# Rework of the routed-expert start-up: tile loads split over two queues, earlier W1 staging on the Vector engine, and Tensor engine warm-up before the expert loop

A Trainium2 kernel in raw Bass, reviewed for correctness before it was run.

## The reference

~~~python
import numpy as np
import jax
import jax.numpy as jnp
def _softmax(x, axis=-1):
    return jax.nn.softmax(x, axis=axis)
def _gelu(x):
    return jax.nn.gelu(x, approximate=True)
def _silu(x):
    return jax.nn.silu(x)
def _sigmoid(x):
    return jax.nn.sigmoid(x)
def _layernorm(x, axis=-1, eps=1e-05):
    m = jnp.mean(x, axis=axis, keepdims=True)
    v = jnp.var(x, axis=axis, keepdims=True)
    return (x - m) / jnp.sqrt(v + eps)
def _scatter_add(tgt, idx, src, axis=0):
    return tgt.at[idx].add(src)
def _segment_sum(src, seg, n):
    return jax.ops.segment_sum(src, seg, n)
kernel_name = 'mk_seq_preln_d1_jaxref_r8_d2c7a4'
def setup_inputs(seed: int=0):
    np.random.seed(seed)
    _w = jnp.asarray
    def _L0_attn_setup():
        import jax, jax.numpy as jnp
        import numpy as np
        key = jax.random.key(seed)
        kx, kt = jax.random.split(key)
        b, n, d = (4, 512, 128)
        x = jax.random.normal(kx, (b, n, d), dtype=jnp.float32)
        t = jax.random.normal(kt, (n, d), dtype=jnp.float32)
        return {'x': x, 't': t}
    _L0_attn_in = _L0_attn_setup()
    def _L0_ffn_setup():
        import jax, jax.numpy as jnp
        import numpy as np
        D = 128
        N_EXP = 8
        TOP_K = 1
        key = jax.random.key(seed)
        ks = jax.random.split(key, 7)
        s = 0.02
        return {'x': jax.random.normal(ks[0], (4, 256, D), jnp.float32), 'gate_w': jax.random.normal(ks[1], (D, N_EXP), jnp.float32) * s, 'gate_b': jnp.zeros((N_EXP,), jnp.float32), 'w1': jax.random.normal(ks[2], (N_EXP, D, 4 * D), jnp.float32) * s, 'b1': jnp.zeros((N_EXP, 4 * D), jnp.float32), 'w2': jax.random.normal(ks[3], (N_EXP, 4 * D, D), jnp.float32) * s, 'b2': jnp.zeros((N_EXP, D), jnp.float32)}
    _L0_ffn_in = _L0_ffn_setup()
    _d = {'L0_attn_x': _L0_attn_in['x'], 'L0_attn_t': _L0_attn_in['t'], 'L0_ffn_gate_w': _L0_ffn_in['gate_w'], 'L0_ffn_gate_b': _L0_ffn_in['gate_b'], 'L0_ffn_w1': _L0_ffn_in['w1'], 'L0_ffn_b1': _L0_ffn_in['b1'], 'L0_ffn_w2': _L0_ffn_in['w2'], 'L0_ffn_b2': _L0_ffn_in['b2']}
    _x0 = _d['L0_attn_x']
    _d['L0_attn_x'] = jax.random.normal(jax.random.fold_in(jax.random.key(seed), 1), (4, 512, 128), dtype=_x0.dtype)
    del _x0
    return _d
def reference(L0_attn_x, L0_attn_t, L0_ffn_gate_w, L0_ffn_gate_b, L0_ffn_w1, L0_ffn_b1, L0_ffn_w2, L0_ffn_b2):
    def _L0_attn_ref(x, t):
        import jax, jax.numpy as jnp
        import numpy as np
        b, n, d = x.shape
        L = 2 * n
        xf = jnp.fft.rfft(x.astype(jnp.float32), n=L, axis=1)
        tf = jnp.fft.rfft(t.astype(jnp.float32), n=L, axis=0)
        y = jnp.fft.irfft(xf * tf[None], n=L, axis=1)[:, :n, :]
        return y.astype(x.dtype)
    def _L0_ffn_ref(x, gate_w, gate_b, w1, b1, w2, b2):
        import jax, jax.numpy as jnp
        import numpy as np
        D = 128
        N_EXP = 8
        TOP_K = 1
        b, s, d = x.shape
        xf = x.reshape(-1, d)
        logits = xf @ gate_w + gate_b
        pb = jax.nn.softmax(logits, axis=-1)
        _, idx = jax.lax.top_k(pb, TOP_K)
        sel = jnp.any(idx[:, :, None] == jnp.arange(N_EXP)[None, None, :], axis=1)
        weights = pb * sel
        def expert_step(acc, params):
            w1e, b1e, w2e, b2e, wgt = params
            h = jax.nn.gelu(xf @ w1e + b1e, approximate=False)
            y = h @ w2e + b2e
            return (acc + wgt[:, None] * y, None)
        out0 = jnp.zeros_like(xf)
        out, _ = jax.lax.scan(expert_step, out0, (w1, b1, w2, b2, weights.T))
        return out.reshape(b, s, d)
    x = L0_attn_x
    x = x + _L0_attn_ref(_layernorm(x, axis=-1), L0_attn_t)
    x = x + _L0_ffn_ref(_layernorm(x, axis=-1), L0_ffn_gate_w, L0_ffn_gate_b, L0_ffn_w1, L0_ffn_b1, L0_ffn_w2, L0_ffn_b2)
    return x
_drawn_inputs = setup_inputs
def setup_inputs(seed=0):
    import zlib
    import numpy as np
    out = dict(_drawn_inputs(seed))
    spreads = {'L0_ffn_gate_b': (0.0, 0.8), 'L0_ffn_b1': (0.0, 0.8), 'L0_ffn_b2': (0.0, 2.0)}
    factors = {'L0_ffn_gate_w': 8.0, 'L0_ffn_w1': 8.0, 'L0_ffn_w2': 8.0}
    for name, (base, spread) in spreads.items():
        noise = np.random.default_rng([zlib.crc32(name.encode()), seed]).standard_normal(out[name].shape)
        drawn = base * np.exp(spread * noise) if base else spread * noise
        out[name] = jnp.asarray(drawn.astype(out[name].dtype))
    for name, factor in factors.items():
        out[name] = (out[name] * factor).astype(out[name].dtype)
    return out
~~~

## The kernel before

This version passed the check below.

~~~python
from contextlib import ExitStack
import concourse.bass as bass
from concourse import mybir
P = 128
ALU = mybir.AluOpType
ACT = mybir.ActivationFunctionType
F32 = mybir.dt.float32
I32 = mybir.dt.int32
U32 = mybir.dt.uint32
AX_X = mybir.AxisListType.X
B, N, D = 4, 512, 128
BLK = 2
S = N // BLK // P
KT = N // 2 // P
G = BLK * B * S
NE = 8
FF = 512
C = FF // P
TILES = G + NE - 1
EPS = 1e-5
ROW = D + 4
RSTD, NMR, WGT, TOK = D, D + 1, D + 2, D + 3
REGION = B * N + P
BLANK = NE * REGION
HG = G // BLK
CH = BLK * S
NOB = 4
WARM = 11
ON_ACT = (2, 3, 4, 4)
ON_ACT2 = 2
M_ID, M_RANK, M_ALT, M_PICK, M_CARRY = 0, P, 2 * P, 2 * P + 2, 2 * P + 2 + NE * B
M_IOTA = M_CARRY + NE * (B + 1)
M_REG = M_IOTA + TILES * NE
M_SEED = M_REG + NE
M_COLS = M_SEED + NE
def build(nc, x, taps, gate_w, gate_b, w1, b1, w2, b2, fwd, inv, misc, tok, out):
    with ExitStack() as ctx:
        def sb(name, shape, dt=F32):
            return ctx.enter_context(nc.sbuf_tensor(name, shape, dt))
        def sem(name):
            return ctx.enter_context(nc.semaphore(name))
        x_sb = sb("x_sb", [P, BLK, B, S, D])
        xn = sb("xn", [P, BLK, S, B, D])
        t_sb = sb("t_sb", [P, BLK, S, D])
        fwd_sb = sb("fwd_sb", [P, S, KT, 2, P])
        inv_sb = sb("inv_sb", [P, KT, 2, S, P])
        misc_sb = sb("misc_sb", [P, M_COLS])
        ones_sb = sb("ones_sb", [P, P])
        tok_sb = sb("tok_sb", [P, G], I32)
        gw_sb = sb("gw_sb", [P, NE])
        gb_sb = sb("gb_sb", [P, NE])
        w1_sb = sb("w1_sb", [P, NE, FF])
        w2_sb = sb("w2_sb", [P, NE, C, D])
        b1_sb = sb("b1_sb", [P, NE, C])
        b2_sb = sb("b2_sb", [P, NE, D])
        st = sb("st", [P, G, 6])
        mv = sb("mv", [P, G, 2])
        var = sb("var", [P, G])
        half = sb("half", [P, G])
        rstd = sb("rstd", [P, G])
        nmr = sb("nmr", [P, G])
        ts = sb("ts", [P, KT, BLK, 2, D])
        k0i = sb("k0i", [P, KT, 2, D])
        t_alt = sb("t_alt", [P, KT, 3, D])
        k1r = sb("k1r", [P, KT, D])
        k1i = sb("k1i", [P, KT, 2, D])
        pr = sb("pr", [P, KT, 3, 2, 2, N])
        ya = sb("ya", [P, KT, BLK, 2, N])
        rows = sb("rows", [P, G, ROW])
        xT = sb("xT", [P, G, P])
        df, ex, sc, pos = (sb(n, [P, CH, NE, B]) for n in ("df", "ex", "sc", "pos"))
        oh = sb("oh", [P, CH + 1, NE, 1 + B])
        cum = sb("cum", [P, CH, NE, 1 + B])
        m8 = sb("m8", [P, CH, 4, B])
        free = sb("free", [P, NE])
        cnt = sb("cnt", [P, NE])
        cnti = sb("cnti", [P, 2, NE], I32)
        ends = sb("ends", [P, 3, NE])
        freei = sb("freei", [P, NE], I32)
        slot = sb("slot", [P, G], U32)
        cmp = sb("cmp", [P, 3, TILES, NE])
        ecnt = sb("ecnt", [P, 2, TILES])
        eidx = sb("eidx", [P, TILES], I32)
        tfirst = sb("tfirst", [P, TILES], I32)
        blank = sb("blank", [P, ROW])
        xs = sb("xs", [P, TILES, ROW])
        xsn = sb("xsn", [P, 4, D])
        xsT = sb("xsT", [P, 4, P])
        wst = sb("wst", [P, 4, C, P])
        hT = sb("hT", [P, 2, C, P])
        yb = sb("yb", [P, 2, D])
        ob = sb("ob", [P, NOB, D])
        ib = sb("ib", [P, NOB, 1], U32)
        warm = sb("warm", [P, 2])
        ps = ctx.enter_context(nc.psum_tensor("ps", [P, 8, 512], F32))
        scratch = nc.dram_tensor("scratch", [BLANK + P, ROW], F32)
        x_in = [[sem(f"x_in{k}{h}") for h in range(2)] for k in range(BLK)]
        t_in, fwd_in, inv_in, misc_in, tok_in = (sem(n) for n in ("t_in", "fwd_in", "inv_in", "misc_in", "tok_in"))
        gate_in, w1_in, w2_in, b1_in, b2_in = (sem(n) for n in ("gate_in", "w1_in", "w2_in", "b1_in", "b2_in"))
        dve_step = sem("dve_step")
        pool_step = sem("pool_step")
        ones_set = sem("ones_set")
        half_set = sem("half_set")
        blank_set, blank_out = sem("blank_set"), sem("blank_out")
        free_row, bn_done, seeded = sem("free_row"), sem("bn_done"), sem("seeded")
        var_done, rstd_done, nmr_done = sem("var_done"), sem("rstd_done"), sem("nmr_done")
        xn_act, xn_dve = sem("xn_act"), sem("xn_dve")
        t_spec, t_copied, k0_done, alt_done, k1_done = (sem(n) for n in ("t_spec", "t_copied", "k0_done", "alt_done", "k1_done"))
        x_spec, prods, y_conv = sem("x_spec"), sem("prods"), sem("y_conv")
        y_spec = [sem(f"y_spec{kt}") for kt in range(KT)]
        sums = sem("sums")
        tok_set = sem("tok_set")
        xt_psum, xt_done, logits = sem("xt_psum"), sem("xt_done"), sem("logits")
        df_done, ex_done, oh_done, cum_done, ranked = (sem(n) for n in ("df_done", "ex_done", "oh_done", "cum_done", "ranked"))
        free_done, blanks_out, tfirst_done = sem("free_done"), sem("blanks_out"), sem("tfirst_done")
        eidx_done, slot_done, rows_out = sem("eidx_done"), sem("slot_done"), sem("rows_out")
        xs_in = [sem(f"xs_in{n}") for n in range(TILES)]
        xsn_done, xsT_psum, xsT_done = sem("xsn_done"), sem("xsT_psum"), sem("xsT_done")
        wst_done, h_psum, h_done = sem("wst_done"), sem("h_psum"), sem("h_done")
        y_psum, yb_done, o_done = sem("y_psum"), sem("yb_done"), sem("o_done")
        o_out = [sem(f"o_out{n}") for n in range(NOB)]
        xng = xn.rearrange("p k s b d -> p (k s b) d")
        ident = misc_sb[:, M_ID:M_ID + P]
        rank_w = misc_sb[:, M_RANK:M_RANK + P]
        alt, nalt = misc_sb[:, M_ALT:M_ALT + 1], misc_sb[:, M_ALT + 1:M_ALT + 2]
        pick = misc_sb[:, M_PICK:M_PICK + NE * B]
        carry = misc_sb[:, M_CARRY:M_IOTA]
        iota = misc_sb[0:1, M_IOTA:M_REG].rearrange("p (t e) -> p t e", e=NE)
        region = misc_sb[:, M_REG:M_SEED]
        seed = misc_sb[:, M_SEED:M_COLS]
        lg_ps = [ps[:, c, 0:NE * B] for c in range(CH)]
        rank_ps = [ps[:, c, NE * B:2 * NE * B] for c in range(CH)]
        free_ps = ps[:, 0, 2 * NE * B:2 * NE * B + NE]
        def x_group(g):
            k, s, b = g // HG, g // B % S, g % B
            return x_sb[:, k, b, s, :]
        def load_groups(n):
            return [n // 2 * HG + s * B + n % 2 * 2 + b for s in range(S) for b in range(2)]
        def x_normalized(eng, n):
            eng.wait_ge(xn_act, sum(ON_ACT[:n]))
            eng.wait_ge(xn_dve, sum(4 - a for a in ON_ACT[:n]))
        def halves(a, k, h):
            return a.rearrange("p (k s h b) -> p k h s b", k=BLK, s=S, h=2)[:, k, h]
        def flat(a):
            return a.rearrange("p e g -> p (e g)")
        def by_group(a):
            return a.rearrange("p e g -> p g e")
        def all_e(a):
            return a.unsqueeze(1).to_broadcast([P, NE, B])
        def blank_tails(eng, experts):
            eng.wait_ge(free_done, 1)
            for e in experts:
                r = eng.value_load(freei[0:1, e:e + 1], min_val=0, max_val=BLANK - P)
                eng.dma_start(scratch[bass.ds(r, P), :], blank[:]).then_inc(blanks_out, 16)
        block = ctx.enter_context(nc.Block())
        @block.sync
        def _(sp):
            xv = x.rearrange("b (k p s) d -> k p b (s d)", k=BLK, s=S)
            def load_x(k, h):
                sp.dma_start(x_sb[:, k, 2 * h:2 * h + 2].rearrange("p b s d -> p b (s d)"),
                             xv[k, :, 2 * h:2 * h + 2, :]).then_inc(x_in[k][h], 16)
            load_x(0, 0)
            sp.dma_start(fwd_sb.rearrange("p a b c d -> p (a b c d)"), fwd).then_inc(fwd_in, 16)
            load_x(0, 1)
            load_x(1, 0)
            load_x(1, 1)
            sp.dma_start(inv_sb.rearrange("p a b c d -> p (a b c d)"), inv).then_inc(inv_in, 16)
            sp.dma_start(tok_sb[:], tok).then_inc(tok_in, 16)
            sp.dma_start(gw_sb[:], gate_w).then_inc(gate_in, 16)
            sp.dma_start(gb_sb[0:1, :], gate_b.partition_broadcast(1)).then_inc(gate_in, 16)
            sp.dma_start(b1_sb[:], b1.rearrange("e (p c) -> p e c", c=C)).then_inc(b1_in, 16)
            sp.dma_start(b2_sb.rearrange("p e d -> p (e d)"),
                          b2.rearrange("e d -> (e d)").partition_broadcast(P)).then_inc(b2_in, 16)
            sp.dma_start(w1_sb[:], w1.rearrange("e d f -> d e f")).then_inc(w1_in, 16)
            sp.dma_start(w2_sb.rearrange("p e c d -> p e (c d)"),
                         w2.rearrange("e (p c) d -> p e (c d)", c=C)).then_inc(w2_in, 16)
            sp.wait_ge(blank_set, 2)
            sp.dma_start(scratch[BLANK:BLANK + P, :], blank[:]).then_inc(blanks_out, 16)
            blank_tails(sp, range(0, NE, 2))
            sp.wait_ge(tfirst_done, 1)
            sp.wait_ge(blanks_out, 16 * (NE + 1))
            sp.wait_ge(rows_out, 16 * G)
            for t in range(TILES):
                r = sp.value_load(tfirst[0:1, t:t + 1], min_val=0, max_val=BLANK)
                sp.dma_start(xs[:, t, :], scratch[bass.ds(r, P), :]).then_inc(xs_in[t], 16)
        @block.scalar
        def _(act):
            act.dma_start(t_sb.rearrange("p k s d -> p k (s d)"),
                          taps.rearrange("(k p s) d -> p k (s d)", k=BLK, s=S)).then_inc(t_in, 16)
            act.dma_start(misc_sb[:], misc).then_inc(misc_in, 16)
            act.wait_ge(half_set, 1)
            nc.scalar.activation(warm[:, 1:2], half[:, 0:1], ACT.Identity)
            def normalize(src, g, scale, bias):
                nc.scalar.activation(xng[:, g, :], src, ACT.Identity, bias=bias, scale=scale).then_inc(xn_act, 1)
            for n in range(2 * BLK):
                act.wait_ge(nmr_done, n + 1)
                for g in load_groups(n)[:ON_ACT[n]]:
                    normalize(x_group(g), g, rstd[:, g:g + 1], nmr[:, g:g + 1])
                if n == 1:
                    for kt in range(KT):
                        act.wait_ge(t_spec, kt + 1)
                        nc.scalar.activation(ts[:, kt].rearrange("p k r d -> p (k r d)"), ps[:, 6 + kt, :],
                                             ACT.Copy).then_inc(t_copied, 1)
                    for kt in range(KT):
                        act.wait_ge(t_copied, kt + 1)
                        nc.scalar.activation(k0i[:, kt, 0, :], ts[:, kt, 0, 1, :], ACT.Copy, scale=-1.0).then_inc(k0_done, 1)
                        nc.scalar.activation(k0i[:, kt, 1, :], ts[:, kt, 0, 1, :], ACT.Copy).then_inc(k0_done, 1)
                    act.wait_ge(misc_in, 16)
                    for kt in range(KT):
                        nc.scalar.activation(t_alt[:, kt, 0:2, :], ts[:, kt, 0], ACT.Copy, scale=alt).then_inc(alt_done, 1)
                        nc.scalar.activation(t_alt[:, kt, 2, :], ts[:, kt, 0, 0, :], ACT.Copy, scale=nalt).then_inc(alt_done, 1)
            def gate_exp(c):
                act.wait_ge(df_done, c + 1)
                nc.scalar.activation(flat(ex[:, c]), flat(df[:, c]), ACT.Exp).then_inc(ex_done, 1)
            act.wait_ge(x_spec, 3 * BLK * KT)
            for c in range(CH):
                act.wait_ge(nmr_done, 2 * BLK + c + 1)
                for g in range(B * c, B * c + ON_ACT2):
                    normalize(rows[:, g, 0:D], g, rows[:, g, RSTD:RSTD + 1], rows[:, g, NMR:NMR + 1])
                if c >= 1:
                    gate_exp(c - 1)
                act.wait_ge(xt_psum, c + 1)
                nc.scalar.activation(xT[:, B * c:B * c + B, :].rearrange("p g d -> p (g d)"),
                                     ps[:, CH + c % 2, :], ACT.Copy).then_inc(xt_done, 1)
            gate_exp(CH - 1)
            act.wait_ge(half_set, 1)
            nc.scalar.activation(warm[:, 0:1], half[:, 0:1], ACT.Gelu)
            act.wait_ge(blank_set, 2)
            blank_tails(act, range(1, NE, 2))
            act.wait_ge(b1_in, 16)
            act.wait_ge(eidx_done, 1)
            def step(t, par):
                e = act.value_load(eidx[0:1, t:t + 1], min_val=0, max_val=NE - 1)
                act.wait_ge(h_psum, t + 1)
                if t >= 2:
                    act.wait_ge(y_psum, t - 1)
                for c in range(C):
                    last = nc.scalar.activation(hT[:, par % 2, c, :], ps[:, 2 + par % 2, c * P:(c + 1) * P], ACT.Gelu,
                                                bias=b1_sb[:, bass.ds(e, 1), c])
                last.then_inc(h_done, 1)
            for t in range(TILES):
                step(t, t % 4)
        @block.gpsimd
        def _(pool):
            nc.gpsimd.memset(ones_sb[:], 1.0).then_inc(ones_set, 1)
            nc.gpsimd.memset(half[:], -0.5).then_inc(half_set, 1)
            nc.gpsimd.memset(blank[:, 0:TOK], 0.0).then_inc(blank_set, 1)
            nc.gpsimd.memset(blank.bitcast(I32)[:, TOK:TOK + 1], B * N).then_inc(blank_set, 1)
            pool.wait_ge(half_set, 1)
            def inv_sqrt(n, r, v, w, mr):
                pool.wait_ge(var_done, n + 1)
                nc.gpsimd.tensor_tensor(r, v, w, ALU.pow).then_inc(rstd_done, 1)
                pool.wait_ge(rstd_done, n + 1)
                nc.gpsimd.tensor_tensor(mr, mr, r, ALU.mult).then_inc(nmr_done, 1)
            for n in range(2 * BLK):
                inv_sqrt(n, *(halves(a, n // 2, n % 2) for a in (rstd, var, half, nmr)))
            for kt in range(KT):
                pool.wait_ge(alt_done, 2 * kt + 2)
                nc.gpsimd.tensor_tensor(k1r[:, kt, :], ts[:, kt, 1, 0, :], t_alt[:, kt, 1, :], ALU.subtract).then_inc(k1_done, 1)
                nc.gpsimd.tensor_tensor(k1i[:, kt, 0, :], t_alt[:, kt, 2, :], ts[:, kt, 1, 1, :], ALU.subtract).then_inc(k1_done, 1)
                nc.gpsimd.tensor_tensor(k1i[:, kt, 1, :], t_alt[:, kt, 0, :], ts[:, kt, 1, 1, :], ALU.add).then_inc(k1_done, 1)
            pool.wait_ge(tok_in, 16)
            nc.gpsimd.tensor_copy(rows.bitcast(I32)[:, :, TOK], tok_sb[:]).then_inc(tok_set, 1)
            for n, (kt, term) in enumerate(((0, 0), (1, 0), (0, 1), (1, 1))):
                pool.wait_ge(prods, n + 1)
                nc.gpsimd.tensor_tensor(ya[:, kt, term], pr[:, kt, term, 0], pr[:, kt, term, 1], ALU.add
                                        ).then_inc(sums if term else y_spec[kt], 1)
            pool.wait_ge(prods, 5)
            nc.gpsimd.tensor_tensor(pr[:, 0, 2, 0], pr[:, 0, 2, 0], pr[:, 0, 2, 1], ALU.add).then_inc(sums, 1)
            RSTD_AFTER = {2: 3}
            def scatter(g):
                nc.gpsimd.indirect_dma_start(
                    out=scratch.ap(), out_offset=bass.IndirectOffsetOnAxis(ap=slot[:, g:g + 1], axis=0),
                    in_=rows[:, g, :], in_offset=None).then_inc(rows_out, 16)
            pool.wait_ge(tok_set, 1)
            def inv_sqrt_x1(c):
                g0, g1 = B * c, B * c + B
                inv_sqrt(2 * BLK + c, rows[:, g0:g1, RSTD], var[:, g0:g1], half[:, g0:g1], rows[:, g0:g1, NMR])
            pool.wait_ge(sums, 3)
            nc.gpsimd.tensor_tensor(ya[:, 0, 1], ya[:, 0, 1], pr[:, 0, 2, 0], ALU.add).then_inc(y_spec[0], 1)
            inv_sqrt_x1(0)
            inv_sqrt_x1(1)
            inv_sqrt_x1(2)
            for g in range(G):
                if g % B == 0:
                    pool.wait_ge(slot_done, g // B + 1)
                if g in RSTD_AFTER:
                    inv_sqrt_x1(RSTD_AFTER[g])
                scatter(g)
            for t in range(TILES):
                pool.wait_ge(o_done, t + 1)
                nc.gpsimd.indirect_dma_start(
                    out=out, out_offset=bass.IndirectOffsetOnAxis(ap=ib[:, t % NOB, :], axis=0),
                    in_=ob[:, t % NOB, :], in_offset=None, bounds_check=B * N - 1, oob_is_err=False
                ).then_inc(o_out[t % NOB], 16)
            for n in range(NOB):
                pool.wait_ge(o_out[n], 16 * len(range(n, TILES, NOB)))
        @block.vector
        def _(dve):
            done = [0]
            def link(ins):
                done[0] += 1
                ins.then_inc(dve_step, 1)
                dve.wait_ge(dve_step, done[0])
            def bn(groups, src):
                for g in groups:
                    last = nc.vector.bn_stats(st[:, g, :], src(g))
                return last
            def aggregate(groups, pick, mr):
                for g in groups:
                    last = nc.vector.bn_aggr(mv[:, g, :], st[:, g, :])
                link(last)
                nc.vector.tensor_scalar(mr, pick(mv[:, :, 0]), -1.0, None, ALU.mult)
                nc.vector.tensor_scalar(pick(var), pick(mv[:, :, 1]), EPS, None, ALU.add).then_inc(var_done, 1)
            def normalize(g, src, r):
                nc.vector.tensor_scalar(xng[:, g, :], src, mv[:, g, 0:1], r, ALU.subtract, ALU.mult).then_inc(xn_dve, 1)
            def stats_x(n):
                dve.wait_ge(x_in[n // 2][n % 2], 16)
                link(bn(load_groups(n), x_group))
                def pick(a):
                    return halves(a, n // 2, n % 2)
                aggregate(load_groups(n), pick, pick(nmr))
            def normalize_x(n):
                dve.wait_ge(rstd_done, n + 1)
                for g in load_groups(n)[ON_ACT[n]:]:
                    normalize(g, x_group(g), rstd[:, g:g + 1])
            stats_x(0)
            normalize_x(0)
            stats_x(1)
            stats_x(2)
            normalize_x(1)
            stats_x(3)
            def times(kt, term, b0=0, b1=B):
                if term == 2:
                    spec = ps[:, 4 + 2 * kt:6 + 2 * kt, :]
                else:
                    spec = ps[:, b0 + kt, :].rearrange("p (r n) -> p r n", r=2)
                spec = spec.rearrange("p r (b d) -> p r b d", d=D)
                re = k1r[:, kt] if term == 1 else ts[:, kt, 0, 0, :]
                im = k1i[:, kt] if term == 1 else k0i[:, kt]
                to = pr[:, kt, term, :, :, b0 * D:b1 * D].rearrange("p n r (b d) -> p n r b d", d=D)
                nc.vector.tensor_tensor(to[:, 0], spec, re.unsqueeze(1).unsqueeze(1).to_broadcast([P, 2, b1 - b0, D]), ALU.mult)
                return nc.vector.tensor_tensor(to[:, 1], spec[:, ::-1], im.unsqueeze(2).to_broadcast([P, 2, b1 - b0, D]),
                                               ALU.mult)
            dve.wait_ge(k0_done, 2 * KT)
            for h in range(2):
                for kt in range(KT):
                    dve.wait_ge(x_spec, 4 * h + 2 * kt + 2)
                    last = times(kt, 0, 2 * h, 2 * h + 2)
                    if h:
                        last.then_inc(prods, 1)
            dve.wait_ge(k1_done, 3 * KT)
            for kt in range(KT):
                times(kt, 1, 0, 2)
                times(kt, 1, 2, 4).then_inc(prods, 1)
            for kt in range(KT):
                dve.wait_ge(x_spec, 10 + 2 * kt)
                times(kt, 2).then_inc(prods, 1)
            def last_spectrum():
                dve.wait_ge(prods, 6)
                link(nc.vector.tensor_tensor(pr[:, 1, 2, 0], pr[:, 1, 2, 0], pr[:, 1, 2, 1], ALU.add))
                dve.wait_ge(sums, 2)
                nc.vector.tensor_tensor(ya[:, 1, 1], ya[:, 1, 1], pr[:, 1, 2, 0], ALU.add).then_inc(y_spec[1], 1)
            def make_x1(c):
                k, s = c // S, c % S
                dve.wait_ge(y_conv, c + 1)
                link(nc.vector.tensor_tensor(rows[:, B * c:B * c + B, 0:D], x_sb[:, k, :, s, :],
                                             ps[:, c, :].rearrange("p (b d) -> p b d", d=D), ALU.add))
                bn(range(B * c, B * c + B), lambda g: rows[:, g, 0:D]).then_inc(bn_done, 1)
            def stats_x1(c):
                g0 = B * c
                dve.wait_ge(bn_done, c + 1)
                aggregate(range(g0, g0 + B), lambda a: a[:, g0:g0 + B], rows[:, g0:g0 + B, NMR])
            def normalize_x1(c):
                dve.wait_ge(rstd_done, 2 * BLK + c + 1)
                for g in range(B * c + ON_ACT2, B * c + B):
                    normalize(g, rows[:, g, 0:D], rows[:, g, RSTD:RSTD + 1])
            def choose(c):
                lg_v = lg_ps[c].rearrange("p (e g) -> p e g", g=B)
                dve.wait_ge(logits, c + 1)
                link(nc.vector.tensor_reduce(m8[:, c, 0], by_group(lg_v), AX_X, ALU.max))
                nc.vector.tensor_tensor(df[:, c], lg_v, all_e(m8[:, c, 0]), ALU.subtract).then_inc(df_done, 1)
                dve.wait_ge(df_done, c + 1)
                link(nc.vector.scalar_tensor_tensor(flat(sc[:, c]), flat(df[:, c]), 0.0, pick, ALU.is_ge, ALU.mult))
                link(nc.vector.tensor_reduce(m8[:, c, 1], by_group(sc[:, c]), AX_X, ALU.max))
                nc.vector.tensor_tensor(oh[:, c, :, 1:], sc[:, c], all_e(m8[:, c, 1]), ALU.is_equal).then_inc(oh_done, 1)
                dve.wait_ge(oh_done, c + 1)
                dve.wait_ge(seeded, c + 1)
                nc.vector.tensor_tensor_scan(flat(cum[:, c]), carry, flat(oh[:, c]), 0.0, ALU.mult, ALU.add).then_inc(cum_done, 1)
                dve.wait_ge(cum_done, c + 1)
                nc.vector.tensor_copy(oh[:, c + 1, :, 0], cum[:, c, :, B]).then_inc(seeded, 1)
            def weigh(c):
                dve.wait_ge(ex_done, c + 1)
                link(nc.vector.tensor_reduce(m8[:, c, 2], by_group(ex[:, c]), AX_X, ALU.add))
                nc.vector.reciprocal(rows[:, B * c:B * c + B, WGT], m8[:, c, 2])
            def place(c):
                dve.wait_ge(ranked, c + 1)
                link(nc.vector.tensor_tensor(pos[:, c], rank_ps[c].rearrange("p (e g) -> p e g", g=B), oh[:, c, :, 1:], ALU.mult))
                link(nc.vector.tensor_reduce(m8[:, c, 3], by_group(pos[:, c]), AX_X, ALU.add))
                nc.vector.tensor_copy(slot[:, B * c:B * c + B], m8[:, c, 3]).then_inc(slot_done, 1)
            nc.vector.tensor_copy(oh[:, 0, :, 0], seed).then_inc(seeded, 1)
            last_spectrum()
            make_x1(0)
            stats_x1(0)
            make_x1(1)
            normalize_x1(0)
            stats_x1(1)
            make_x1(2)
            normalize_x1(1)
            stats_x1(2)
            choose(0)
            normalize_x1(2)
            weigh(0)
            place(0)
            make_x1(3)
            stats_x1(3)
            choose(1)
            normalize_x1(3)
            weigh(1)
            place(1)
            choose(2)
            weigh(2)
            place(2)
            choose(3)
            weigh(3)
            place(3)
            dve.wait_ge(free_row, 1)
            link(nc.vector.tensor_copy(free[0:1, :], free_ps[0:1, :]))
            nc.vector.tensor_copy(freei[0:1, :], free[0:1, :]).then_inc(free_done, 1)
            link(nc.vector.tensor_tensor(cnt[0:1, :], free[0:1, :], region[0:1, :], ALU.subtract))
            link(nc.vector.tensor_scalar(cnti[0:1, 0], cnt[0:1, :], float(P - 1), None, ALU.add))
            link(nc.vector.tensor_scalar(cnti[0:1, 1], cnti[0:1, 0], 7, None, ALU.logical_shift_right))
            link(nc.vector.tensor_tensor_scan(ends[0:1, 0], ones_sb[0:1, 0:NE], cnti[0:1, 1], 0.0, ALU.mult, ALU.add))
            link(nc.vector.tensor_tensor(ends[0:1, 1], ends[0:1, 0], cnti[0:1, 1], ALU.subtract))
            def per_tile(a):
                return a.unsqueeze(1).to_broadcast([1, TILES, NE])
            nc.vector.tensor_tensor(cmp[0:1, 0], per_tile(ends[0:1, 0]), iota, ALU.is_le)
            nc.vector.tensor_tensor(cmp[0:1, 1], per_tile(ends[0:1, 1]), iota, ALU.is_le)
            link(nc.vector.tensor_tensor(cmp[0:1, 2], iota, per_tile(ends[0:1, 1]), ALU.subtract))
            nc.vector.tensor_reduce(ecnt[0:1, 0], cmp[0:1, 0], AX_X, ALU.add)
            nc.vector.tensor_tensor(cmp[0:1, 1], cmp[0:1, 1], cmp[0:1, 0], ALU.subtract)
            link(nc.vector.scalar_tensor_tensor(cmp[0:1, 2], cmp[0:1, 2], float(P), per_tile(region[0:1, :]),
                                                ALU.mult, ALU.add))
            link(nc.vector.scalar_tensor_tensor(cmp[0:1, 2], cmp[0:1, 2], float(-BLANK), cmp[0:1, 1], ALU.add, ALU.mult))
            nc.vector.tensor_scalar(eidx[0:1, :], ecnt[0:1, 0], float(NE - 1), None, ALU.min).then_inc(eidx_done, 1)
            link(nc.vector.tensor_reduce(ecnt[0:1, 1], cmp[0:1, 2], AX_X, ALU.add))
            nc.vector.tensor_scalar(tfirst[0:1, :], ecnt[0:1, 1], float(BLANK), None, ALU.add).then_inc(tfirst_done, 1)
            dve.wait_ge(eidx_done, 1)
            dve.wait_ge(w1_in, 16)
            dve.wait_ge(b2_in, 16)
            expert = {}
            def finish(t, par):
                e = expert.pop(t)
                dve.wait_ge(y_psum, t + 1)
                nc.vector.tensor_tensor(yb[:, par % 2, :].unsqueeze(1), ps[:, 4 + par % 2, 0:D].unsqueeze(1),
                                        b2_sb[:, bass.ds(e, 1), :], ALU.add).then_inc(yb_done, 1)
                if t >= NOB:
                    dve.wait_ge(o_out[par], (t - par) * (16 // NOB))
                nc.vector.tensor_copy(ib[:, par, :], xs.bitcast(U32)[:, t, TOK:TOK + 1])
                dve.wait_ge(yb_done, t + 1)
                nc.vector.scalar_tensor_tensor(ob[:, par, :], yb[:, par % 2, :], xs[:, t, WGT:WGT + 1], xs[:, t, 0:D],
                                               ALU.mult, ALU.add).then_inc(o_done, 1)
            def step(t, par):
                if 0 <= t + 2 < TILES:
                    u = t + 2
                    e = expert[u] = dve.value_load(eidx[0:1, u:u + 1], min_val=0, max_val=NE - 1)
                    if u >= 4:
                        dve.wait_ge(h_psum, u - 3)
                    nc.vector.tensor_copy(wst[:, (par + 2) % 4], w1_sb[:, bass.ds(e, 1), :].rearrange("p e (q c) -> p (e c) q", c=C)
                                          ).then_inc(wst_done, 1)
                if t + 3 < TILES:
                    u = t + 3
                    dve.wait_ge(xs_in[u], 16)
                    if u >= 4:
                        dve.wait_ge(xsT_psum, u - 3)
                    nc.vector.tensor_scalar(xsn[:, u % 4, :], xs[:, u, 0:D], xs[:, u, RSTD:RSTD + 1], xs[:, u, NMR:NMR + 1],
                                            ALU.mult, ALU.add).then_inc(xsn_done, 1)
                if 0 <= t + 2 < TILES:
                    dve.wait_ge(xsT_psum, t + 3)
                    nc.vector.tensor_copy(xsT[:, (par + 2) % 4, :], ps[:, par % 2, 0:P]).then_inc(xsT_done, 1)
                if t >= 1:
                    finish(t - 1, (par - 1) % 4)
            for t in range(-3, TILES + 1):
                step(t, t % 4)
        @block.tensor
        def _(pe):
            def transform(dst, kt, ri, rhs):
                for s in range(S):
                    last = nc.tensor.matmul(dst, fwd_sb[:, s, kt, ri, :], rhs[s], start=(s == 0), stop=(s == S - 1))
                return last
            pe.wait_ge(ones_set, 1)
            for _ in range(WARM):
                nc.tensor.matmul(ps[:, 0, 0:P], ones_sb[:], ones_sb[:], start=True, stop=True)
            pe.wait_ge(fwd_in, 16)
            pe.wait_ge(t_in, 16)
            for kt in range(KT):
                for k in range(BLK):
                    for ri in range(2):
                        q = (2 * k + ri) * D
                        last = transform(ps[:, 6 + kt, q:q + D], kt, ri, [t_sb[:, k, s, :] for s in range(S)])
                last.then_inc(t_spec, 1)
            for k, b0, b1 in ((0, 0, 2), (0, 2, 4), (1, 0, 4)):
                x_normalized(pe, 2 * k + b1 // 2)
                for kt in range(KT):
                    for ri in range(2):
                        if k:
                            to = ps[:, 4 + 2 * kt + ri, :]
                        else:
                            to = ps[:, b0 + kt, ri * 2 * D:(ri + 1) * 2 * D]
                        if k and kt:
                            pe.wait_ge(t_copied, ri + 1)
                        transform(to, kt, ri, [xn[:, k, s, b0:b1, :] for s in range(S)]
                                  ).then_inc(x_spec, 1)
            def inverse(c, n):
                k, s = c // S, c % S
                kt = 1 - n if k else n
                pe.wait_ge(y_spec[kt], k + 1)
                for ri in range(2):
                    last = nc.tensor.matmul(ps[:, c, :], inv_sb[:, kt, ri, s, :], ya[:, kt, k, ri, :],
                                            start=(n == 0 and ri == 0), stop=(n == 1 and ri == 1))
                if n == 1:
                    last.then_inc(y_conv, 1)
            pe.wait_ge(inv_in, 16)
            pe.wait_ge(prods, 4)
            def transposes(c):
                pe.wait_ge(xn_act, sum(ON_ACT) + ON_ACT2 * (c + 1))
                pe.wait_ge(xn_dve, G - sum(ON_ACT) + (B - ON_ACT2) * (c + 1))
                if c >= 2:
                    pe.wait_ge(xt_done, c - 1)
                for b in range(B):
                    last = nc.tensor.transpose(ps[:, CH + c % 2, b * P:(b + 1) * P], xng[:, B * c + b, :], ident)
                last.then_inc(xt_psum, 1)
            def gate_logits(c):
                lg_v = lg_ps[c].rearrange("p (e g) -> p g e", g=B)
                nc.tensor.matmul(lg_v, ones_sb[0:1, :], gb_sb[0:1, :].unsqueeze(1).to_broadcast([1, B, NE]),
                                 start=True, stop=False)
                pe.wait_ge(xt_done, c + 1)
                for b in range(B):
                    last = nc.tensor.matmul(lg_v[:, b, :], xT[:, B * c + b, :], gw_sb[:], start=False, stop=(b == B - 1))
                last.then_inc(logits, 1)
            def keep_warm(n):
                for _ in range(n):
                    nc.tensor.matmul(ps[:, 7, 0:P], ones_sb[:], ones_sb[:], start=True, stop=True)
            def ranks(c):
                rank_v = rank_ps[c].rearrange("p (e g) -> p e g", g=B)
                pe.wait_ge(oh_done, c + 1)
                nc.tensor.matmul(rank_v, rank_w, oh[:, c, :, 1:], start=True, stop=False)
                pe.wait_ge(cum_done, c + 1)
                nc.tensor.matmul(rank_v, ones_sb[:], cum[:, c, :, 1:], start=False, stop=True).then_inc(ranked, 1)
            inverse(0, 0)
            inverse(0, 1)
            inverse(1, 0)
            inverse(1, 1)
            inverse(2, 0)
            inverse(2, 1)
            pe.wait_ge(misc_in, 16)
            pe.wait_ge(gate_in, 32)
            pe.wait_ge(prods, 6)
            transposes(0)
            inverse(3, 0)
            gate_logits(0)
            inverse(3, 1)
            transposes(1)
            ranks(0)
            gate_logits(1)
            transposes(2)
            keep_warm(9)
            ranks(1)
            gate_logits(2)
            transposes(3)
            keep_warm(6)
            ranks(2)
            gate_logits(3)
            keep_warm(6)
            ranks(3)
            nc.tensor.matmul(free_ps, ones_sb[:], cum[:, CH - 1, :, B], start=True, stop=True).then_inc(free_row, 1)
            pe.wait_ge(w2_in, 16)
            pe.wait_ge(eidx_done, 1)
            pe.wait_ge(free_done, 1)
            def step(t, par):
                if t + 2 < TILES:
                    u = t + 2
                    pe.wait_ge(xsn_done, u + 1)
                    if u >= 2:
                        pe.wait_ge(xsT_done, u - 1)
                    nc.tensor.transpose(ps[:, par % 2, 0:P], xsn[:, (par + 2) % 4, :], ident).then_inc(xsT_psum, 1)
                if 0 <= t + 1 < TILES:
                    u = t + 1
                    pe.wait_ge(xsT_done, u + 1)
                    pe.wait_ge(wst_done, u + 1)
                    if u >= 2:
                        pe.wait_ge(h_done, u - 1)
                    for c in range(C):
                        last = nc.tensor.matmul(ps[:, 3 - par % 2, c * P:(c + 1) * P], wst[:, (par + 1) % 4, c, :],
                                                xsT[:, (par + 1) % 4, :], start=True, stop=True)
                    last.then_inc(h_psum, 1)
                if t >= 0:
                    e = pe.value_load(eidx[0:1, t:t + 1], min_val=0, max_val=NE - 1)
                    pe.wait_ge(h_done, t + 1)
                    if t >= 2:
                        pe.wait_ge(yb_done, t - 1)
                    for c in range(C):
                        last = nc.tensor.matmul(ps[:, 4 + par % 2, 0:D], hT[:, par % 2, c, :], w2_sb[:, bass.ds(e, 1), c, :],
                                                start=(c == 0), stop=(c == C - 1))
                    last.then_inc(y_psum, 1)
            for t in range(-2, TILES):
                step(t, t % 4)
_INS = ['L0_attn_x', 'L0_attn_t', 'L0_ffn_gate_w', 'L0_ffn_gate_b', 'L0_ffn_w1', 'L0_ffn_b1', 'L0_ffn_w2', 'L0_ffn_b2']
def _constants(np):
    L = 2 * N // BLK
    k = np.arange(L // 2)
    n = np.arange(N // BLK)
    th = 2 * np.pi * np.outer(n, k + 0.5) / L
    f = np.stack([np.cos(th), -np.sin(th)], 1)
    fwd = f.reshape(P, S, 2, KT, P).transpose(0, 1, 3, 2, 4)
    inv = (f * (2.0 / L)).reshape(P, S, 2, KT, P).transpose(4, 3, 2, 1, 0)
    misc = np.zeros((P, M_COLS))
    misc[:, M_ID:M_ID + P] = np.eye(P)
    misc[:, M_RANK:M_RANK + P] = np.triu(np.ones((P, P)), 1) - 1
    misc[:, M_ALT] = 1 - 2 * (np.arange(P) % 2)
    misc[:, M_ALT + 1] = -misc[:, M_ALT]
    misc[:, M_PICK:M_CARRY] = np.repeat(np.arange(NE, 0, -1), B)
    misc[:, M_CARRY:M_IOTA] = np.tile(np.arange(B + 1) > 0, NE)
    misc[:, M_IOTA:M_REG] = np.repeat(np.arange(TILES), NE)
    misc[:, M_REG:M_SEED] = np.arange(NE) * REGION
    misc[:, M_SEED:] = np.arange(NE) * (REGION // P)
    kk, ss, bb = np.meshgrid(np.arange(BLK), np.arange(S), np.arange(B), indexing="ij")
    tok = (bb * N + kk * (N // BLK) + ss).reshape(1, G) + S * np.arange(P)[:, None]
    return (fwd.reshape(P, -1).astype(np.float32), inv.reshape(P, -1).astype(np.float32),
            misc.astype(np.float32), tok.astype(np.int32))
def kernel(**inputs):
    import numpy as _np
    import concourse.bacc as _bacc
    from concourse import mybir as _mybir
    from concourse.bass_utils import run_bass_kernel_spmd as _run
    nc = _bacc.Bacc("TRN2", target_bir_lowering=False, num_devices=1)
    arrays, args = {}, []
    named = [(n, _np.ascontiguousarray(inputs[n])) for n in _INS]
    named += list(zip(("fwd", "inv", "misc", "tok"), map(_np.ascontiguousarray, _constants(_np))))
    for name, a in named:
        arrays[f"in_{name}_dram"] = a
        args.append(nc.dram_tensor(f"in_{name}_dram", a.shape, _mybir.dt.from_np(a.dtype), kind="ExternalInput").ap())
    out = nc.dram_tensor("out_0_dram", (B * N, D), _mybir.dt.float32, kind="ExternalOutput").ap()
    build(nc, *args, out)
    r = _run(nc, [arrays], core_ids=[0])
    return r.results[0]["out_0_dram"].reshape(B, N, D)
~~~

## The change

The change shortens the gap between routing and the expert loop. Tile 1 of the gathered rows is loaded from the Activation queue while SP loads the other tiles. The Vector engine copies the first three W1 slices before any row tile has arrived and afterwards stays three tiles ahead. The Tensor engine waits until most of the row scatter is through and then runs sixteen filler matmuls, so that its clock is up when the expert loop begins.

~~~diff
--- before.py
+++ after.py
@@ -151,8 +151,15 @@
             eng.wait_ge(free_done, 1)
             for e in experts:
                 r = eng.value_load(freei[0:1, e:e + 1], min_val=0, max_val=BLANK - P)
                 eng.dma_start(scratch[bass.ds(r, P), :], blank[:]).then_inc(blanks_out, 16)
+        def load_tiles(eng, tiles):
+            eng.wait_ge(tfirst_done, 1)
+            eng.wait_ge(blanks_out, 16 * (NE + 1))
+            eng.wait_ge(rows_out, 16 * G)
+            for t in tiles:
+                r = eng.value_load(tfirst[0:1, t:t + 1], min_val=0, max_val=BLANK)
+                eng.dma_start(xs[:, t, :], scratch[bass.ds(r, P), :]).then_inc(xs_in[t], 16)
         block = ctx.enter_context(nc.Block())
         @block.sync
         def _(sp):
             xv = x.rearrange("b (k p s) d -> k p b (s d)", k=BLK, s=S)
@@ -176,14 +183,9 @@
                          w2.rearrange("e (p c) d -> p e (c d)", c=C)).then_inc(w2_in, 16)
             sp.wait_ge(blank_set, 2)
             sp.dma_start(scratch[BLANK:BLANK + P, :], blank[:]).then_inc(blanks_out, 16)
             blank_tails(sp, range(0, NE, 2))
-            sp.wait_ge(tfirst_done, 1)
-            sp.wait_ge(blanks_out, 16 * (NE + 1))
-            sp.wait_ge(rows_out, 16 * G)
-            for t in range(TILES):
-                r = sp.value_load(tfirst[0:1, t:t + 1], min_val=0, max_val=BLANK)
-                sp.dma_start(xs[:, t, :], scratch[bass.ds(r, P), :]).then_inc(xs_in[t], 16)
+            load_tiles(sp, [t for t in range(TILES) if t != 1])
         @block.scalar
         def _(act):
             act.dma_start(t_sb.rearrange("p k s d -> p k (s d)"),
                           taps.rearrange("(k p s) d -> p k (s d)", k=BLK, s=S)).then_inc(t_in, 16)
@@ -226,8 +228,9 @@
             act.wait_ge(half_set, 1)
             nc.scalar.activation(warm[:, 0:1], half[:, 0:1], ACT.Gelu)
             act.wait_ge(blank_set, 2)
             blank_tails(act, range(1, NE, 2))
+            load_tiles(act, [1])
             act.wait_ge(b1_in, 16)
             act.wait_ge(eidx_done, 1)
             def step(t, par):
                 e = act.value_load(eidx[0:1, t:t + 1], min_val=0, max_val=NE - 1)
@@ -459,16 +462,19 @@
                 nc.vector.tensor_copy(ib[:, par, :], xs.bitcast(U32)[:, t, TOK:TOK + 1])
                 dve.wait_ge(yb_done, t + 1)
                 nc.vector.scalar_tensor_tensor(ob[:, par, :], yb[:, par % 2, :], xs[:, t, WGT:WGT + 1], xs[:, t, 0:D],
                                                ALU.mult, ALU.add).then_inc(o_done, 1)
+            def hold_w1(u):
+                e = expert[u] = dve.value_load(eidx[0:1, u:u + 1], min_val=0, max_val=NE - 1)
+                if u >= 4:
+                    dve.wait_ge(h_psum, u - 3)
+                nc.vector.tensor_copy(wst[:, u % 4], w1_sb[:, bass.ds(e, 1), :].rearrange("p e (q c) -> p (e c) q", c=C)
+                                      ).then_inc(wst_done, 1)
+            for u in range(3):
+                hold_w1(u)
             def step(t, par):
-                if 0 <= t + 2 < TILES:
-                    u = t + 2
-                    e = expert[u] = dve.value_load(eidx[0:1, u:u + 1], min_val=0, max_val=NE - 1)
-                    if u >= 4:
-                        dve.wait_ge(h_psum, u - 3)
-                    nc.vector.tensor_copy(wst[:, (par + 2) % 4], w1_sb[:, bass.ds(e, 1), :].rearrange("p e (q c) -> p (e c) q", c=C)
-                                          ).then_inc(wst_done, 1)
+                if t >= 0 and t + 3 < TILES:
+                    hold_w1(t + 3)
                 if t + 3 < TILES:
                     u = t + 3
                     dve.wait_ge(xs_in[u], 16)
                     if u >= 4:
@@ -476,8 +482,10 @@
                     nc.vector.tensor_scalar(xsn[:, u % 4, :], xs[:, u, 0:D], xs[:, u, RSTD:RSTD + 1], xs[:, u, NMR:NMR + 1],
                                             ALU.mult, ALU.add).then_inc(xsn_done, 1)
                 if 0 <= t + 2 < TILES:
                     dve.wait_ge(xsT_psum, t + 3)
+                    if t + 2 >= 4:
+                        dve.wait_ge(h_psum, t - 1)
                     nc.vector.tensor_copy(xsT[:, (par + 2) % 4, :], ps[:, par % 2, 0:P]).then_inc(xsT_done, 1)
                 if t >= 1:
                     finish(t - 1, (par - 1) % 4)
             for t in range(-3, TILES + 1):
@@ -576,8 +584,10 @@
             nc.tensor.matmul(free_ps, ones_sb[:], cum[:, CH - 1, :, B], start=True, stop=True).then_inc(free_row, 1)
             pe.wait_ge(w2_in, 16)
             pe.wait_ge(eidx_done, 1)
             pe.wait_ge(free_done, 1)
+            pe.wait_ge(rows_out, 16 * (G - 3))
+            keep_warm(16)
             def step(t, par):
                 if t + 2 < TILES:
                     u = t + 2
                     pe.wait_ge(xsn_done, u + 1)
~~~

## The check

The check is the build for the chip, then a run in the instruction-level simulator with its race detector on. The run must end, and the outputs must be finite and agree with the reference within bounds. The ways it can end:

A. it passes
B. a data race: two accesses to the same memory (SBUF, PSUM or DRAM) that nothing orders, a PSUM bank conflict among them
C. a semaphore race: a wait that different increments can meet, or an increment or clear that is not ordered with a wait and can change what the wait sees
D. deadlock or hang: instructions wait on each other for ever, whether the build finds the cycle, the simulator stops, or the run times out
E. NaN or inf turns up in an output or on the way
F. wrong values: finite, but they differ from the reference by more than the check allows
G. a read of memory that was never written or still holds another tile's data, or an access out of bounds
H. the build refuses the kernel: no space, an operand or instruction that the hardware rules do not allow, or a check of the builder such as low-precision accumulation
I. the chip stops the program with an error

## The review, before the run

Constants: G = 16 scatters, TILES = 23, NE = 8. `rows_out` ends at 256 and `blanks_out` at 144.

**`rows_out`, the new wait on the Tensor engine (least trusted).** Pool issues sixteen indirect DMAs, each ending `.then_inc(rows_out, 16)`. Within a group of four, nothing waits between one scatter and the next, so several are in flight together. `pe.wait_ge(rows_out, 16 * (G - 3))` waits for 208 of 256.

The sum 208 does not name thirteen particular scatters. The Trainium skill's page "DMA: Bandwidth & Descriptors" says that a DMA's increments come from separate engines as each finishes. When two DMAs share a semaphore, a later one's early increments can fill an earlier one's count. Scatters 13 to 15 (counting from 0) can therefore help meet this wait while an earlier one is unfinished. Issue order on Pool's queue does not order the completions.

Every other wait on a semaphore shared by several DMAs in flight asks for the full total:
- `rows_out` at 256;
- `blanks_out` at 144;
- `gate_in` at 32.

Where one DMA must be told apart, the code spends a semaphore on it: 23 for `xs_in`, four for `x_in`. `o_out` has one DMA in flight per slot. The new wait is the only partial one. No data hangs on it, since the fillers read `ones_sb` and write an unused bank, so values would stay right. A detector that checks semaphore waits themselves would still object.

**Filler matmuls.** `keep_warm(16)` writes `ps[:, 7, 0:P]`. Bank 7 was last read by the `times(1, 2)` products, and the Tensor engine already passed `pe.wait_ge(prods, 6)`. The expert loop uses banks 0 to 5. Safe.

**Split tile loads.** Both callers of `load_tiles` wait for `tfirst_done`, `blanks_out` at 144 and `rows_out` at 256 before reading `scratch`. SP covers all tiles but 1, and Activation covers tile 1. Each `xs_in[t]` gets exactly 16, and the `xs` slices are disjoint. Activation has issued its blank tails before it waits, so no cycle forms.

**`wst`.** `hold_w1` runs for 0, 1, 2 and then for t+3 with t = 0..19. That is 23 copies, each tile once, in order. The first three follow `dve.wait_ge(eidx_done, 1)` and `dve.wait_ge(w1_in, 16)`. Tile u reuses slot u % 4 after `dve.wait_ge(h_psum, u - 3)`, when tile u-4's matmuls are complete. Tile 3 is the first use of its slot. The Tensor engine still waits for `wst_done` at u+1. `expert[u]` is set before `finish(u)` pops it, with about one more register live.

**`xsT`.** The old W1 copy's `h_psum` wait also protected this slot. The new `dve.wait_ge(h_psum, t - 1)` asks for the same count for tile t+2, including t = 20, where no W1 copy is left to do.

**Deadlock.** Vector step t waits for `h_psum` ≥ t, the hidden matmul of tile t-1. That needs `xsT` of tile t-1 (Vector step t-3), `wst` of tile t-1 (step t-4), and the transpose of tile t, whose `xsn` comes from step t-3. The second-layer matmul ahead of it needs a `yb` from step t-4. All lie earlier. At t = 1 the wait is for tile 0, which needs only Vector step -2. The scatters behind the Tensor engine's new wait depend on `slot_done`, which needs nothing after that wait.

**Other.** Shapes, dtypes, arithmetic and allocations are unchanged. The W1 view is the old one. No new unwritten read appears: each `xs` read follows its own `xs_in` wait.

Chances: A 0.23, B 0.03, C 0.67, D 0.02, E 0.01, F 0.01, G 0.01, H 0.02, I 0.00.

Forecast: C

## The result

The version failed with a semaphore race.

~~~text
SemaphoreRace: PE (I-2956) waits for semaphore $153 rows_out >= 208, which can be met by Pool (I-1537) (incremented it to 16), Pool (I-1540) (incremented it to 32), Pool (I-1547) (incremented it to 48), Pool (I-1550) (incremented it to 64), Pool (I-1554) (incremented it to 80), Pool (I-1557) (incremented it to 96), Pool (I-1560) (incremented it to 112), Pool (I-1563) (incremented it to 128), Pool (I-1567) (incremented it to 144), Pool (I-1570) (incremented it to 160), Pool (I-1573) (incremented it to 176), Pool (I-1576) (incremented it to 192), Pool (I-1580) (incremented it to 208) and also by Pool (I-1550) (incremented it to 64), Pool (I-1554) (incremented it to 80), Pool (I-1557) (incremented it to 96), Pool (I-1560) (incremented it to 112), Pool (I-1563) (incremented it to 128), Pool (I-1567) (incremented it to 144), Pool (I-1570) (incremented it to 160), Pool (I-1573) (incremented it to 176), Pool (I-1576) (incremented it to 192), Pool (I-1580) (incremented it to 208), Pool (I-1583) (incremented it to 224), Pool (I-1586) (incremented it to 240), Pool (I-1589) (incremented it to 256): on hardware the wait may pass after either.
~~~

## The repair

A later version passed the same check. Against the failing version:

~~~diff
--- before.py
+++ after.py
@@ -585,8 +585,8 @@
             pe.wait_ge(w2_in, 16)
             pe.wait_ge(eidx_done, 1)
             pe.wait_ge(free_done, 1)
-            pe.wait_ge(rows_out, 16 * (G - 3))
-            keep_warm(16)
+            pe.wait_ge(blanks_out, 16 * (NE + 1))
+            keep_warm(14)
             def step(t, par):
                 if t + 2 < TILES:
                     u = t + 2
~~~

## Why

**The fault.** Pool sends sixteen scatters through `scatter(g)` for `g in range(G)`, with G = BLK * B * S = 2 * 4 * 2 = 16. Each ends `.then_inc(rows_out, 16)`, so the semaphore finishes at 256. The change adds a wait on the Tensor engine at 208:

`pe.wait_ge(rows_out, 16 * (G - 3))`

Between scatters Pool waits only on `slot_done` and, before scatter 2, on `var_done` and `rstd_done` inside `inv_sqrt`. None of these is a completion of an earlier scatter. No line holds scatter 13, 14 or 15 back until scatter 0, 1 or 2 has landed.

A count of 208 therefore means "thirteen scatters' worth of increments", and several sets of scatters can supply it.

**How the message follows.** The tool lists two sets of thirteen.
- The first runs from I-1537 (to 16) to I-1580 (to 208). These are the first thirteen increments of the simulated run.
- The second runs from I-1550 (to 64) to I-1589 (to 256). It drops the first three increments and takes in the last three, I-1583, I-1586 and I-1589.

Both sum to 13 * 16 = 208. The message ends "on hardware the wait may pass after either". `load_tiles` waits on the same semaphore with `eng.wait_ge(rows_out, 16 * G)`, which only all sixteen can meet, and the tool does not name it.

**The repair.** One line removes the fault: `pe.wait_ge(rows_out, 16 * (G - 3))` becomes `pe.wait_ge(blanks_out, 16 * (NE + 1))`. The semaphore `blanks_out` receives one increment of 16 from the copy to `scratch[BLANK:BLANK + P, :]`, four from SP's `blank_tails(sp, range(0, NE, 2))` and four from Activation's `blank_tails(act, range(1, NE, 2))`. That is nine, or 144, and the wait asks for 144. Only the whole set can meet it, whatever order the DMAs finish in.

This is a cure and does not merely silence the check, because the wait now has one meaning. It is a different meaning, though. The fillers now wait for the blank rows to be written and are no longer tied to the completion of the scatters.

`keep_warm(16)` to `keep_warm(14)` has nothing to do with the race, since the fillers neither raise nor wait on `rows_out`. The rest of the change is untouched by the repair and passed with it: `load_tiles` on two queues, `hold_w1`, and the new `h_psum` wait before the `xsT` copy.

**Not settled.** No run separates the two repaired lines; that the filler count is irrelevant is read from the code. Nothing shown tells whether the new starting point keeps the Tensor engine's clock up as well as the old one. To keep close to the original timing, the first thirteen scatters could increment a semaphore of their own, waited for at its full 208, with `load_tiles` waiting for both totals (not run).

## On a chip

The ambiguity is real on the chip: the Trainium skill's page "DMA: Bandwidth & Descriptors" says that DMAs in flight on one semaphore can fill each other's counts. By the code it would do no harm to values here, because the wait guards only `keep_warm(16)`, which reads `ones_sb` and writes bank 7, and the tile loads wait for the full 256. At most the start of the filler matmuls, and of the Tensor engine work behind them, shifts; no chip run is shown.

## The review in hindsight

The review was right. The deciding step was to compare the threshold with the final total, "208 of 256", and then to ask which scatters could make up the sum. It said "Scatters 13 to 15 (counting from 0) can therefore help meet this wait while an earlier one is unfinished", and those are the last three increments in the tool's second list. It also kept the question of harm apart from the question of the check: the data was safe, yet a detector of semaphore waits would object.

One sentence is inexact: "Within a group of four, nothing waits between one scatter and the next." `RSTD_AFTER = {2: 3}` puts `inv_sqrt_x1(3)` before scatter 2, and that waits on `var_done` and `rstd_done`. Neither wait concerns a scatter's completion, so the conclusion stands. The sound form is that no wait on Pool between scatters is on `rows_out` or on anything that follows from a scatter's completion.

## What to carry to other kernels

When a change adds a wait on a semaphore that several DMAs raise, compare its threshold with the sum of the increments of all DMAs that can have been issued by then. Where nothing holds the later DMAs back until the earlier ones have landed, a threshold below that sum names a count and not a set of DMAs, and issue order on one queue does not make it a set. Wait for the full total, give the subset its own semaphore and wait for that one's full total, or, where the wait guards no data, pick another event whose total is exact. Apply this to waits that only steer timing too, since here the check refused one that guarded no data.
